# A change to a kernel

A Trainium2 kernel in raw Bass. Each change is traced through the code before it is run; then its result is given, and at the end why.

## The inputs

From the reference program:

~~~python
kernel_name = 'mk_gps_d1_gnn_r8_0aa927'
~~~

The reference program's inputs, by name, type and shape:

~~~text
x: float32 [6250, 256]
src: int32 [200000]
dst: int32 [200000]
L0_gnn_W: float32 [256, 256]
L0_gnn_attn_fc: float32 [4, 128]
L0_gnn_ln_gamma: float32 [256]
L0_gnn_ln_beta: float32 [256]
L0_gnn_ffn_w: float32 [256, 256]
L0_gnn_ffn_b: float32 [256]
L0_mix_Wqkv: float32 [768, 256]
L0_mix_bqkv: float32 [768]
L0_mix_Wproj: float32 [256, 256]
L0_mix_bproj: float32 [256]
L0_mix_temperature: float32 [1, 8, 1, 1]
L0_ffn_gamma: float32 [256]
L0_ffn_beta: float32 [256]
L0_ffn_Wr: float32 [256, 8]
L0_ffn_br: float32 [8]
L0_ffn_W1: float32 [8, 256, 512]
L0_ffn_b1: float32 [8, 512]
L0_ffn_W2: float32 [8, 512, 256]
L0_ffn_b2: float32 [8, 256]
~~~

## The kernel

This version passes the check below. Parts that the changes do not touch are left out, as marked.

~~~python
import math
from contextlib import ExitStack
import numpy as np
import concourse.bass as bass
from concourse import mybir
F32 = mybir.dt.float32
I32 = mybir.dt.int32
BF16 = mybir.dt.bfloat16
ALU = mybir.AluOpType
ACT = mybir.ActivationFunctionType
AX = mybir.AxisListType
P = 128
N = 6250
C = 256
E = 200000
NT = -(-N // P)
# ... lines 17 to 20 left out
MH, MD = 8, 32
# ... lines 22 to 26 left out
TAIL = MD // 2 + MD + 1
FCH = MAIN // P
HEAD2 = 64
# ... lines 30 to 35 left out
SORTED = 1
KEYS = 1 << SEQ
LEVELS = SEQ + 7
ROWBITS = 13
# ... lines 40 to 43 left out
U = 4
GE = U * P
NGR = -(-E // GE)
STEPS = -(-(NGR + NT - 1) // 4) * 4
LAPS = STEPS // 4
AGT = STEPS - NGR + 1
PLAN = 512
# ... lines 51 to 62 left out
SCALE = float(MD) ** 0.25
# ... lines 64 to 69 left out
class At:
    def __init__(self, lap, slot, per):
        self.lap, self.slot, self.per = lap, slot, per
    @property
    def n(self):
        return self.lap * self.per + self.slot
    def __add__(self, d):
        s = self.slot + d
        return At(self.lap + s // self.per, s % self.per, self.per)
    def fixed(self):
        return isinstance(self.lap, int)
    def inside(self, end):
        return not self.fixed() or self.n < end
    def after(self, n):
        return not self.fixed() or self.n >= n
class Order:
    def __init__(self, engine, sem, idle=None):
        self.engine, self.sem, self.idle, self.count = engine, sem, idle, 0
    def mark(self, instruction):
        instruction.then_inc(self.sem, 1)
        self.count = self.count + 1
    def settle(self, alone=True):
        self.engine.wait_ge(self.sem, self.count)
        if self.idle is not None and alone:
            self.engine.sem_inc(self.idle, 1)
    def then(self, instruction, alone=True):
        self.mark(instruction)
        self.settle(alone)
# ... lines 98 to 103 left out
def _build(nc, t, ctx):
# ... lines 105 to 118 left out
    ident = sb("ident", [P, P])
# ... lines 120 to 139 left out
    tables = sb("tables", [97, PLAN], I32)
    istep, gslot, gneed, first_step = (tables[p:p + 1, :] for p in (0, 32, 64, 96))
# ... lines 142 to 144 left out
    col_step = sb("col_step", [P, PLAN, U], I32)
    row_step = sb("row_step", [P, PLAN, U])
# ... lines 147 to 164 left out
    key = [carve(KEYS), carve(KEYS)]
# ... lines 166 to 191 left out
    plan = carve(4, GE)
    planf = carve(2, 4, GE)
    start_b = carve(NGR)
    junk2 = carve(NGR)
    pc = carve(32)
# ... lines 197 to 204 left out
    feat_tail = carve(2, 2, HEAD2)
# ... lines 206 to 215 left out
    coef = carve(2)
# ... lines 217 to 229 left out
    both = carve(GT, XE)
    scan = carve(2, GT * XE)
    slot = carve(GT, XE)
# ... lines 233 to 279 left out
    pbank = [ctx.enter_context(nc.psum_tensor(f"bank{i}", [P, 512], F32)) for i in range(8)]
# ... lines 281 to 297 left out
    qkn_done = sem("qkn_done")
# ... lines 299 to 307 left out
    s_pint = sem("s_pint")
    s_pT = sem("s_pT")
    s_pTc = sem("s_pTc")
    s_plan = sem("s_plan")
    s_dmax = sem("s_dmax")
    s_dmax_all = sem("s_dmax_all")
    s_rowtab = sem("s_rowtab")
# ... lines 315 to 426 left out
    def alone(engine, s, value):
        engine.wait_ge(s, value)
        engine.sem_inc(idle, 1)
    block = ctx.enter_context(nc.Block())
    @block.sync
    def _(sp):
        sp.wait_ge(s_vconst, 1)
        sp.dma_start(key[0][0:EP, 0:EF].bitcast(I32), t["src"].rearrange("(p f) -> p f", p=EP)).then_inc(s_edges_in, 16)
        sp.dma_start(key[1][0:EP, 0:EF].bitcast(I32), t["dst"].rearrange("(p f) -> p f", p=EP)).then_inc(s_edges_in, 16)
        def store_tile(a):
            rows = bass.ds(a.n * P, P)
            sp.wait_ge(proj_copied, a.n + 1)
            sp.dma_start(table[rows, :], whs[:, a.slot, :]).then_inc(st_out[a.slot], 16)
            sp.wait_ge(qkn_done, a.n + 1)
# ... lines 441 to 451 left out
        sp.dma_start(sorted_dram.rearrange("(p g) e -> p (g e)", p=P), key[SORTED][:, :].bitcast(I32)).then_inc(s_sorted_out, 16)
        for i in range(2):
            sp.wait_ge(st_out[i], 48 * ((NT + 1 - i) // 2))
        sp.wait_ge(s_plan, 1)
        sp.dma_start(w_proj[:, :, :], t["WprojT"].rearrange("(c p) n -> p c n", p=P)).then_inc(s_w3, 16)
        def load_k(pair, j, s):
# ... lines 458 to 462 left out
            sp.dma_start(unit_in[:, s, :], kv_dram[bass.ds((4 * j + s) * P, P), pair, :]).then_inc(unit_loaded[s], 16)
        def load_q(q, s):
# ... lines 465 to 468 left out
            sp.dma_start(unit_in[:, s, 0:2 * XD], q_dram[bass.ds(q * P, P), s * 2 * XD:(s + 1) * 2 * XD]).then_inc(unit_loaded[s], 16)
        def store_mix(q):
            sp.wait_ge(mix_copied, q + 1)
            sp.dma_start(mix_dram[bass.ds(q * P, P), :], mixo[:, :]).then_inc(mix_stored, 16)
        early = [(dst[:, :, :], t[name].rearrange("(c p) n -> p c n", p=P), s_w4) for dst, name in ((ffw, "ffn_w"), (wr, "Wr"))]
        early += [(dst[:, :], t[name].partition_broadcast(P), s_w4)
                  for dst, name in ((ff_b, "ffn_b"), (b_proj, "bproj"))]
        early += [(dst[:, :], t[name].rearrange("(c p) -> p c", p=P), s_w4) for dst, name in ((gn_g, "ln_gamma"), (gn_b, "ln_beta"), (gm, "gamma"), (bt, "beta"))]
        early += [(br[0:XE, :], t["br"].rearrange("(n a) -> n a", a=1), s_w4)]
        early += [(w2[:, e, :, :], t["W2"][e].rearrange("(c p) n -> p c n", p=P), s_w4e) for e in range(XE)]
        for pair in range(PAIRS):
# ... lines 480 to 485 left out
            for dst, src, loaded in early[pair::PAIRS]:
                sp.dma_start(dst, src, allow_slow_non_contiguous=True).then_inc(loaded, 16)
# ... lines 488 to 505 left out
        def load_residual(g):
# ... lines 507 to 510 left out
            dst = own(g, g_b)
            sp.dma_start(dst[:, 0:GT - 1, :], t["x"][g * TOK:g * TOK + full, :].rearrange("(a p) n -> p a n", p=P)).then_inc(x4_loaded[g % 2], 16)
            rest = P if g < NG - 1 else LAST
            sp.dma_start(dst[0:rest, GT - 1, :], t["x"][g * TOK + full:g * TOK + full + rest, :]).then_inc(x4_loaded[g % 2], 16)
# ... lines 515 to 529 left out
        def load_first(b):
            for n in range(BOFF[b], BOFF[b] + 3):
# ... lines 532 to 536 left out
                r = sp.value_load(tile_r[0:1, n:n + 1].bitcast(I32), min_val=0, max_val=XE * SEG[b] - P)
                sp.dma_start(x_t[:, n % 3, :], xs_dram[b][bass.ds(r, P), :]).then_inc(xs_in[n % 3], 16)
# ... lines 539 to 583 left out
    def _(pool):
        o = Order(pool, pord_s, idle)
        o.mark(pool.memset(ident[:], 0.0))
        o.settle()
        o.mark(pool.affine_select(out=ident[:], in_=ident[:], compare_op=ALU.not_equal, fill=1.0, base=0,
# ... lines 589 to 591 left out
        o.settle()
# ... lines 593 to 598 left out
        o.settle()
# ... lines 600 to 612 left out
        o.settle()
        pool.sem_inc(s_const, 2)
        n = 0
        for dst, src in (
# ... lines 617 to 623 left out
        ):
            pool.dma_start(dst, src).then_inc(s_w, 16)
# ... lines 626 to 630 left out
        for h in range(GH):
            for part, col in ((1, h), (0, GH + h)):
                pool.dma_start(a_blk[GD * (h % 2):GD * (h % 2) + GD, h // 2, col:col + 1],
# ... lines 634 to 636 left out
        o.then(pool.tensor_scalar(fac[:, 0:MH], fac[:, 0:MH], SCALE * SCALE, None, ALU.mult))
        o.then(pool.memset(fac[:, MH:2 * MH], SCALE))
# ... lines 639 to 656 left out
            norms(At(i, 0, 2))
            norms(At(i, 1, 2))
        o.count = base + 2 * PER * (NT // 2 - 1)
        for n in range(NT - 3, NT):
            norms(At(n // 2, n % 2, 2))
        pool.wait_ge(s_dmax, 1)
        pool.partition_all_reduce(dmax[:], mxs[:], P, bass.bass_isa.ReduceOp.max).then_inc(s_dmax_all, 1)
        pool.wait_ge(s_sorted_out, 16)
        pool.wait_ge(s_pidx, 1)
# ... lines 666 to 673 stand in the diff
            if k.after(4):
                alone(pool, gathered[k.slot], 16 * U * k.lap)
            pool.tensor_copy(ixbuf[:, k.slot, :].bitcast(I32), col_step[:, bass.ds(k.n, 1), :].rearrange("p a u -> p (a u)")).then_inc(idx_ready, 1)
        def gather(k):
            if k.after(4):
                free = pool.value_load(first_step[0:1, bass.ds(k.n - 3, 1)], min_val=1, max_val=STEPS)
            if (k + 1).inside(NGR):
                take_index(k + 1)
# ... lines 682 to 684 left out
            for u in range(U):
                pool.indirect_dma_start(G[:, k.slot, u, :], None, table,
                                        bass.IndirectOffsetOnAxis(ap=ixbuf[:, k.slot, u:u + 1].bitcast(I32), axis=0)
# ... lines 688 to 690 left out
        def report(k):
            pool.wait_ge(gathered[k.slot], 16 * U * (k.lap + 1))
            pool.sem_inc(landed, 1)
# ... lines 694 to 696 left out
        with pool.Fori(1, NGR // 4) as i:
            for s in range(4):
                gather(At(i, s, 4))
        for s in range(NGR % 4):
            gather(At(NGR // 4, s, 4))
        report(At(NGR // 4, NGR % 4 - 1, 4))
# ... lines 703 to 705 left out
        pool.partition_all_reduce(mxs[:], dmax[:], P, bass.bass_isa.ReduceOp.max).then_inc(s_mall, 1)
# ... lines 707 to 723 left out
        def prepare(g, part):
# ... lines 725 to 732 left out
            if part == 8:
                b = tiles_of[g * GT]
                pool.wait_ge(routed, g + 1)
                for i in range(GT * g, GT * (g + 1)):
                    for k in range(2):
                        pool.indirect_dma_start(xs_dram[b], bass.IndirectOffsetOnAxis(ap=slots[:, k, i:i + 1].bitcast(I32), axis=0),
                                                agg[:, i, 0:C], None).then_inc(scattered, 16)
        def clear_ends(b):
            pool.wait_ge(listed, b + 1)
            for e in range(XE):
                pool.indirect_dma_start(xs_dram[b], bass.IndirectOffsetOnAxis(ap=zidx[:, b, e:e + 1].bitcast(I32), axis=0),
                                        zeros[:, :], None).then_inc(scattered, 16)
        def gather_rows(i):
# ... lines 746 to 753 left out
            for k in range(2):
                pool.indirect_dma_start(yg[:, s, k, :], None, y_dram[b],
                                        bass.IndirectOffsetOnAxis(ap=places[:, k, i:i + 1].bitcast(I32), axis=0)).then_inc(yg_in[s], 16)
        for g, part in ((0, 0), (1, 0), (0, 2), (0, 3), (1, 2), (1, 3), (0, 8), (1, 8)):
# ... lines 758 to 768 left out
    def _(act):
# ... lines 770 to 772 left out
        def load_x(a):
            if a.after(2):
                act.wait_ge(xn_done, a.n - 1)
            if a.fixed() and a.n == NT - 1:
                act.dma_start(xb[0:LAST, a.slot, :], t["x"][(NT - 1) * P:N, :]).then_inc(x_loaded[a.slot], 16)
            else:
                act.dma_start(xb[:, a.slot, :], t["x"][bass.ds(a.n * P, P), :]).then_inc(x_loaded[a.slot], 16)
# ... lines 780 to 798 left out
        def squares(a):
# ... lines 800 to 803 left out
            act.activation(sq[:, s, 0:C], pbank[2 + s][:, 0:C], ACT.Square, scale=SCALE)
            act.activation(sq[:, s, C:2 * C], pbank[2 + s][:, C:2 * C], ACT.Square).then_inc(sq_done, 1)
        def scaled(a, part):
# ... lines 807 to 811 left out
            for h in range(MH):
                out = qs[:, s, h * XD:h * XD + MD] if part == 0 else kvs[:, s, h // 2, (h % 2) * XD:(h % 2) * XD + MD]
                j = part * MH + h
                ins = act.activation(out, pbank[2 + s][:, j * MD:(j + 1) * MD], ACT.Copy, scale=rfac[:, s, j:j + 1])
            o.mark(ins)
            if part == 1:
                o.settle()
                x = XD - MD
                q2 = qs[:, s, :].rearrange("p (h d) -> p h d", d=XD)
                act.activation(q2[:, :, MD:XD], q2[:, :, 0:x], ACT.Copy)
                act.activation(over(kvs[:, s, 0, :], [[KVW, PAIRS], [XD, 2], [1, x]], MD),
                               over(kvs[:, s, 0, :], [[KVW, PAIRS], [XD, 2], [1, x]]), ACT.Copy).then_inc(qkn_done, 1)
        def copy_proj(a):
# ... lines 825 to 830 left out
            act.activation(sd_tab[:, bass.ds(a.n, 1), :].rearrange("p a n -> p (a n)"), pbank[6 + s][:, C:WIDTH1], ACT.Copy).then_inc(proj_copied, 1)
        def tile1(a):
            squares(a)
            if a.inside(NT - 1):
# ... lines 835 to 837 left out
            if a.inside(NT - 3):
                load_x(a + 3)
            if a.inside(NT - 1):
# ... lines 841 to 844 left out
            if a.inside(NT - 3):
# ... lines 846 to 866 left out
        for part in range(2):
            scaled(At(NT // 2, 0, 2), part)
        act.wait_ge(s_plan, 1)
        act.wait_ge(s_rowtab, 1)
        def copy_oht(k):
# ... lines 872 to 874 left out
            i = act.value_load(istep[0:1, bass.ds(k.n, 1)], min_val=0, max_val=AGT - 1)
            o.mark(act.activation(rowt[:, s, :], row_pl[:, bass.ds(i, 1), :, :].rearrange("p a b n -> p (a b n)"), ACT.Copy))
            act.wait_ge(rows_made, k.n + 1)
            o.mark(act.activation(away[:, s % 2, :], pbank[0][:, :], ACT.Abs, bias=minus_p[:, 0:1]))
            o.settle()
            act.sem_inc(rows_taken, 1)
            act.activation(OHT[:, s, :, :].rearrange("p u n -> p (u n)"), away[:, s % 2, :], ACT.Relu, scale=-1.0, bias=ones[:, 0:1]).then_inc(oht_done, 1)
        def exps(k):
# ... lines 883 to 885 left out
            act.activation(Gw[:, k.slot % 2, :, C:TW], eb[:, k.slot % 2, 2, :].rearrange("p (u h) -> p u h", u=U), ACT.Exp).then_inc(w_done, 1)
        def lap(i, mode="", q=None):
            for s in range(4):
                k = At(i, s, 4)
                if (k + 3).inside(STEPS):
# ... lines 891 to 893 left out
                if (k + 1).inside(STEPS):
# ... lines 895 to 899 left out
        def copy_yst(q):
            act.wait_ge(y_made, 4 * q + 4)
            for p0 in (0, 64):
                o.mark(act.activation(ysT[p0:p0 + V1, :], pbank[7][p0:p0 + V1, :], ACT.Copy))
            o.settle()
            act.sem_inc(yst_copied, 1)
# ... lines 906 to 929 left out
        for pair in range(PAIRS):
# ... lines 931 to 942 left out
            for p0 in (MAIN, MAIN + HEAD2):
                o.mark(act.activation(kvT[:, p0:p0 + HEAD2], pbank[6][:, 0:HEAD2], ACT.Copy))
            o.settle()
            act.sem_inc(kvt_copied, 1)
# ... lines 947 to 962 left out
        act.wait_ge(w_done, STEPS)
        act.sem_inc(s_act3_end, 1)
# ... lines 965 to 967 left out
        def copy_transposed(g, ph):
            for j in range(4):
# ... lines 970 to 973 left out
                o.settle()
                act.sem_inc(tr_copied, 1)
        def copy_logits(g):
# ... lines 977 to 980 left out
            o.settle()
            act.sem_inc(log_copied, 1)
# ... lines 983 to 996 left out
        def load_tile(n):
            b = batch_of[n]
            r = act.value_load(tile_r[0:1, n:n + 1].bitcast(I32), min_val=0, max_val=XE * SEG[b] - P)
            act.wait_ge(xt_made4, n - 2)
            act.dma_start(x_t[:, n % 3, :], xs_dram[b][bass.ds(r, P), :]).then_inc(xs_in[n % 3], 16)
# ... lines 1002 to 1009 left out
        def take_w1(n):
            if n == 0 or batch_of[n] != batch_of[n - 1]:
                act.wait_ge(listed, batch_of[n] + 1)
            e = act.value_load(tile_e[0:1, n:n + 1].bitcast(I32), min_val=0, max_val=XE - 1)
            if n >= 2:
                act.wait_ge(h_done, n - 1)
            act.activation(w1_t[:, n % 2, :], w1[:, bass.ds(e, 1), :].rearrange("p a n -> p (a n)"), ACT.Copy).then_inc(w1_taken, 1)
        act.wait_ge(eps_ask, 1)
        act.activation(den[:, :, :], den[:, :, :], ACT.Exp).then_inc(eps_done, 1)
        for g, part in ((0, 2), (1, 2), (0, 5), (1, 5), (0, 7), (1, 7)):
# ... lines 1020 to 1025 left out
        o.settle()
# ... lines 1027 to 1042 left out
    def _(dve):
        o = Order(dve, vord_s)
        o.mark(dve.memset(key[0][:, :].bitcast(I32), PADKEY))
        o.mark(dve.memset(key[1][:, :].bitcast(I32), 0))
        o.settle()
        dve.sem_inc(s_vconst, 1)
# ... lines 1049 to 1051 left out
        neg3 = neg_big[:, :].rearrange("p (u n) -> p u n", u=U)
# ... lines 1053 to 1056 left out
        o.settle()
        o.mark(dve.memset(row_pl[:, :, 0, 0:GH], BIG))
        dve.wait_ge(s_const, 2)
        o.mark(dve.memset(pc[:, 0:1], 1.0))
        o.settle()
        for j in range(7):
            o.then(dve.tensor_scalar(flipi[:, 0:1], flip[:, 0:1].bitcast(I32), j, 1, ALU.logical_shift_right, ALU.bitwise_and))
            o.then(dve.tensor_copy(pc[:, 10:11], flipi[:, 0:1]))
            o.then(dve.tensor_scalar(pc[:, 1 + j:2 + j], pc[:, 10:11], -2.0, 1.0, ALU.mult, ALU.add))
        o.mark(dve.memset(pc[:, 8:9], 1.0))
        o.settle()
        o.then(dve.tensor_tensor(pc[:, 16:24], pc[:, 1:9], pc[:, 0:8], ALU.mult))
        dve.wait_ge(s_edges_in, 32)
        k0 = key[0][0:EP, 0:EF].bitcast(I32)
        k1 = key[1][0:EP, 0:EF].bitcast(I32)
        o.then(dve.tensor_scalar(k0, k0, ROWBITS, KEYTOP, ALU.logical_shift_left, ALU.bitwise_or))
        o.then(dve.tensor_tensor(k0, k0, k1, ALU.bitwise_or))
        turns = [0]
        def sum_squares():
            turns[0] += 1
            while due_sums and due_sums[0][0] <= turns[0]:
# ... lines 1078 to 1083 left out
                dve.tensor_reduce(rsum[:, s, :], sq[:, s, :].rearrange("p (h d) -> p h d", d=MD), AX.X, ALU.add).then_inc(sums_done, 1)
        cur = 0
        def compare(bit, updown):
            nonlocal cur
            a, b = key[cur][:, :], key[1 - cur][:, :]
# ... lines 1089 to 1101 left out
            o.settle()
            cur = 1 - cur
        def swap32():
            nonlocal cur
            o.mark(dve.transpose(key[1 - cur][:, :], key[cur][:, :]))
            sum_squares()
            o.settle()
# ... lines 1109 to 1112 left out
        for m in range(SEQ, LEVELS + 1):
            if m == 17 or m == 18:
                dst = 0
            else:
                dst = 1 - cur
            o.then(dve.tensor_scalar(key[dst][:, :], key[cur][:, :], pc[:, 16 + m - SEQ:17 + m - SEQ], None, ALU.mult))
            cur = dst
            for bit in range(m - SEQ - 1, 4, -1):
                assert cur == 0
                w = 32 << (bit - 5)
                for p0 in range(0, P, w):
                    p1 = p0 ^ w
                    o.mark(dve.tensor_copy(key[1][p0:p0 + w, :], key[0][p1:p1 + w, :]))
                o.settle()
                for p0 in range(0, P, w):
                    op = ALU.max if p0 & w else ALU.min
                    o.mark(dve.tensor_tensor(key[0][p0:p0 + w, :], key[0][p0:p0 + w, :], key[1][p0:p0 + w, :], op))
                o.settle()
# ... lines 1131 to 1137 left out
        assert cur == SORTED and not due_sums
        dve.sem_inc(s_sorted, 1)
        per_row = KEYS // GE
        o.then(dve.tensor_reduce(lows[:, 0, :], key[SORTED][:, :].rearrange("p (g e) -> p g e", g=per_row), AX.X, ALU.min))
        o.then(dve.tensor_scalar(lows[:, 1, :].bitcast(I32), lows[:, 0, :].bitcast(I32), ROWBITS + 7, 63, ALU.logical_shift_right, ALU.bitwise_and))
        o.then(dve.tensor_copy(lows[:, 0, :], lows[:, 1, :].bitcast(I32)))
        o.then(dve.tensor_tensor(lows[:, 0, :], lows[:, 0, :], lows[:, 2, :], ALU.add))
        spots = planf[:, 0, 0, :].rearrange("p (q g) -> p q g", g=per_row)
        o.then(dve.tensor_tensor(spots, ident[:, :].unsqueeze(2).to_broadcast([P, P, per_row]),
                                 lows[:, 0, :].unsqueeze(1).to_broadcast([P, P, per_row]), ALU.mult))
        dve.sem_inc(s_firsts_b, 1)
# ... lines 1149 to 1151 left out
        dve.sem_inc(s_dmax, 1)
        dve.wait_ge(s_firsts_b, 2)
        o.then(dve.tensor_copy(start_b[:, :], pbank[0][:, 0:NGR]))
        o.then(dve.memset(start_b[:, 0:1], 0.0))
        o.mark(dve.tensor_copy(first_step[:, 0:NGR], start_b[96:97, :]))
        for b in range(4):
            o.then(dve.tensor_scalar(junk2[:, :], start_b[:, :], dsp[:, b:b + 1], None, ALU.is_le, ALU.add, accum_out=pc[:, b:b + 1]))
        o.then(dve.tensor_scalar(pc[:, 0:4], pc[:, 0:4], -1.0, None, ALU.add))
        o.then(dve.tensor_copy(pidx[:, :], pc[:, 0:4]))
        o.mark(dve.tensor_scalar(pc[:, 12:16], pc[:, 0:4], 1.0, None, ALU.add))
        o.then(dve.tensor_scalar(lows[:, 1, :].bitcast(I32), pidx[:, :], 3, None, ALU.bitwise_and))
        o.mark(dve.tensor_copy(pc[:, 16:20], lows[:, 1, :].bitcast(I32)))
        o.then(dve.tensor_tensor(pc[:, 4:8], dsp[:, 0:4], pc[:, 0:4], ALU.subtract))
# ... lines 1165 to 1170 stand in the diff
        o.mark(dve.tensor_copy(row_tab[:, :, 0:GH], sd_tab[:, :, GH:2 * GH]))
        o.then(dve.tensor_tensor(sh, sd_tab[:, :, GH:2 * GH], dmax[:].unsqueeze(1).to_broadcast([P, NT, GH]), ALU.add))
        o.then(dve.scalar_tensor_tensor(sh, sh, 0.2, sh, ALU.mult, ALU.max))
        scratch = planf[:, 1, :, :].rearrange("p b e -> p (b e)")
        part, rest = scratch[:, 0:NT * 8].rearrange("p (t n) -> p t n", t=NT), scratch[:, NT * 8:NT * 16].rearrange("p (t n) -> p t n", t=NT)
        pb = scratch[:, NT * 16:NT * 20].bitcast(BF16).rearrange("p (t n) -> p t n", t=NT)
        o.then(dve.tensor_copy(rest, rs2))
        for j in range(3):
            o.then(dve.tensor_copy(pb, rest))
            o.mark(dve.tensor_copy(row_pl[:, 0:NT, j + 1, 0:GH], pb[:, :, 0:GH]))
# ... lines 1181 to 1232 stand in the diff
        def one_hot(k):
            s = k.slot
            if k.after(4):
                dve.wait_ge(agg_made, k.n - 3)
# ... lines 1237 to 1248 stand in the diff
                dve.wait_ge(w_done, k.n - 1)
            o.then(dve.tensor_tensor(z, ps[:, :, 0:GH], G[:, bass.ds(slot, 1), :, C:TW].rearrange("p a u n -> p (a u) n"), ALU.add))
# ... lines 1251 to 1259 stand in the diff
                              G[:, bass.ds(slot, 1), :, 0:C].rearrange("p a u (h d) -> p (a u) h d", h=GH), over_h, ALU.mult).then_inc(gw_done, 1)
        def row_tile(k):
            return dve.value_load(istep[0:1, bass.ds(k.n, 1)], min_val=0, max_val=AGT - 1)
        def add(k, i):
            dve.wait_ge(agg_made, k.n + 1)
            if k.after(1):
                alone(dve, agg_added, k.n)
            row = agg[:, bass.ds(i, 1), :].rearrange("p a n -> p (a n)")
            dve.tensor_tensor(row, row, pbank[1 + k.slot % 2][:, 0:TW], ALU.add).then_inc(agg_added, 1)
        def features(unit, s, loads, used):
            dve.wait_ge(unit_loaded[s], 16 * loads)
            used()
            f, ft = feat[:, s % 2, :, :], feat_tail[:, s % 2, :, :]
            x = unit_in[:, s, :]
            h = MD // 2
            dve.tensor_tensor(f.rearrange("p h (d i) -> p h d i", i=MD), over(x, [[XD, 2], [0, h], [1, MD]]),
                              over(x, [[XD, 2], [1, h], [1, MD]]), ALU.mult).then_inc(feat_done, 1)
            dve.tensor_tensor(ft[:, :, 0:h], over(x, [[XD, 2], [1, h]]), over(x, [[XD, 2], [1, h]], h), ALU.mult).then_inc(feat_done, 1)
            dve.tensor_copy(ft[:, :, h:h + MD], over(x, [[XD, 2], [1, MD]])).then_inc(feat_done, 1)
# ... lines 1279 to 1294 left out
            features(NT * PAIRS + 4 * q + s, s, per_pair * PAIRS + q + 1, used)
        def normalise_y(q):
            dve.wait_ge(untr_made, q + 1)
            y3 = over(pbank[6][:, :], [[64, MH], [1, V1]])
            o.then(dve.reciprocal(yrec[:, :], y3[:, :, 0]))
            if not isinstance(q, int) or q > 0:
                dve.wait_ge(yt_made, q)
            o.then(dve.tensor_tensor(ysb[:, :].rearrange("p (h d) -> p h d", h=MH), y3[:, :, 1:V1],
# ... lines 1303 to 1317 stand in the diff
                    one_hot(k + 3)
        def q_extra(q):
            def extra(s):
                q_features(q, s)
                if s == 1 and not (isinstance(q, int) and q == 0):
                    normalise_y(q - 1)
            return extra
# ... lines 1325 to 1331 stand in the diff
            lap(l0, lambda s: k_features(pair, 0, s))
            base = o.count
            per = 4 * STEP
            with dve.Fori(1, KL - 1) as j:
                o.laps(j - 1, base, per)
                lap(j + l0, lambda s: k_features(pair, j, s))
            o.count = base + per * (KL - 2)
            lap(l0 + KL - 1, lambda s: k_features(pair, KL - 1, s) if s == 0 else None)
            for half_ in range(2):
                dve.wait_ge(kvc_made, 2 * pair + half_ + 1)
                if half_ == 0:
                    for c in range(FCH):
                        src = over(pbank[7][:, :], [[HEAD2, 2], [1, V1]], c * P)
                        o.mark(dve.tensor_scalar(kvm[:, 2 * pair:2 * pair + 2, c, :], src, coef[:, 0:1] if c == 0 else 1.0 / N, None, ALU.mult))
                else:
                    for p0 in (0, HEAD2):
                        o.mark(dve.tensor_scalar(kv_tail[p0:p0 + TAIL, pair, p0:p0 + V1], pbank[7][p0:p0 + TAIL, p0:p0 + V1], coef[p0:p0 + TAIL, 1:2], None, ALU.mult))
                o.settle()
                dve.sem_inc(kvc_copied, 1)
# ... lines 1351 to 1366 left out
        dve.wait_ge(agg_added, STEPS)
        o.then(dve.tensor_reduce(dmax[:], zmax[:].rearrange("p u h -> p h u"), AX.X, ALU.max))
        dve.sem_inc(s_edges_end, 1)
# ... lines 1370 to 1372 left out
        def variance(g, src, scale, shift):
            m = mv[:, g % 2, :, :]
            for j in range(GT):
                o.mark(dve.bn_stats(st[:, j, :], src[:, j, :]))
            o.settle()
            for j in range(GT):
                o.mark(dve.bn_aggr(m[:, j, :], st[:, j, :]))
            o.settle()
            o.then(dve.tensor_scalar(m[:, :, 1], m[:, :, 1], scale, shift, ALU.mult, ALU.add))
            dve.sem_inc(var_ready, 1)
        def norm(g, ph, src, dst):
            dve.wait_ge(rstd_ready, turn(g, ph) + 1)
            for j in range(GT):
                o.mark(dve.tensor_scalar(dst[:, j, :], src[:, j, :], mv[:, g % 2, j, 0:1], rs[:, g % 2, j:j + 1], ALU.subtract, ALU.mult))
            o.settle()
# ... lines 1388 to 1394 left out
        def prepare(g, part):
# ... lines 1396 to 1398 left out
            if part == 0:
# ... lines 1400 to 1402 left out
                o.settle()
# ... lines 1404 to 1406 left out
            if part == 1:
                norm(g, 0, xg, gc)
                dve.sem_inc(tr_ready, 1)
            if part == 3:
# ... lines 1411 to 1418 left out
                dve.sem_inc(x1_ready, 1)
                variance(g, gb, 1.0 + LN_EPS, LN_EPS * LN_EPS)
            if part == 4:
                xn2 = agg[:, tiles, 0:C]
                norm(g, 1, gb, xn2)
                dve.sem_inc(tr_ready, 1)
            if part == 6:
# ... lines 1426 to 1434 left out
                o.settle()
                if g == NG - 1:
                    o.mark(dve.tensor_scalar(ma[:, GT - 1, :], ma[:, GT - 1, :], edge[:, 3:4], None, ALU.mult))
                    o.mark(dve.tensor_scalar(mb[:, GT - 1, :], mb[:, GT - 1, :], edge[:, 3:4], None, ALU.mult))
                    o.settle()
                o.then(dve.tensor_tensor(both[:, :, :], ma, mb, ALU.add))
                dve.sem_inc(mask_ready, 1)
                o.then(dve.tensor_tensor(w[:, :, 0], r2[:, :, 0], r1[:, :, 0], ALU.subtract))
                dve.sem_inc(rexp_ask, 1)
# ... lines 1444 to 1448 left out
            if part == 8:
# ... lines 1450 to 1454 left out
                while d < GT:
                    o.mark(dve.tensor_tensor(vb[:, d:GT, :], va[:, d:GT, :], va[:, 0:GT - d, :], ALU.add))
                    o.mark(dve.tensor_copy(vb[:, 0:d, :], va[:, 0:d, :]))
                    o.settle()
                    va, vb = vb, va
                    d *= 2
                o.then(dve.tensor_tensor(slot[:, :, :], va, total, ALU.subtract))
# ... lines 1462 to 1473 left out
                o.settle()
                dve.sem_inc(routed, 1)
# ... lines 1476 to 1478 left out
        def make_list(b):
            padded, shifted, step = few[:, 1, :], few[:, 2, :].bitcast(I32), few[:, 3, :]
            o.mark(dve.tensor_scalar(few[:, 6, :], seg_end[:, :], minus_p[:, 0:1], None, ALU.subtract))
            o.then(dve.tensor_tensor(few[:, 0, :], seg_end[:, :], seg_at[:, :], ALU.subtract))
            o.mark(dve.tensor_copy(zidx[:, b, :].bitcast(I32), few[:, 6, :]))
            o.then(dve.tensor_scalar(shifted, few[:, 0, :], float(P - 1), None, ALU.add))
            o.then(dve.tensor_scalar(shifted, shifted, 7, None, ALU.logical_shift_right))
# ... lines 1486 to 1490 left out
            while d < XE:
                o.mark(dve.tensor_tensor(eb_[:, d:XE], ea[:, d:XE], ea[:, 0:XE - d], ALU.add))
                o.mark(dve.tensor_copy(eb_[:, 0:d], ea[:, 0:d]))
                o.settle()
# ... lines 1495 to 1508 left out
            dve.sem_inc(listed, 1)
            nt = GT * (BATCHES[b][1] - BATCHES[b][0])
            t0 = GT * BATCHES[b][0]
            o.then(dve.tensor_tensor(few[:, 7, :], ea, padded, ALU.subtract))
            o.then(dve.tensor_scalar(few[:, 7, :], few[:, 7, :], float(P), None, ALU.mult))
            o.then(dve.tensor_tensor(few[:, 7, :], few[:, 7, :], seg_at[:, :], ALU.subtract))
# ... lines 1515 to 1520 left out
            dve.sem_inc(placed, 1)
        def second(n):
# ... lines 1523 to 1525 left out
            e = dve.value_load(tile_e[0:1, n:n + 1].bitcast(I32), min_val=0, max_val=XE - 1)
# ... lines 1527 to 1529 left out
            dve.tensor_tensor(y_t[:, s, :], pbank[6 + n % 2][:, 0:C], b2[:, bass.ds(e, 1), :].rearrange("p a n -> p (a n)"), ALU.add).then_inc(ye_done, 1)
# ... lines 1531 to 1537 left out
        o.settle()
        dve.sem_inc(s_fold, 1)
# ... lines 1540 to 1547 left out
        o.settle()
        dve.sem_inc(s_fold, 1)
# ... lines 1550 to 1553 left out
        o.then(dve.tensor_tensor(den[:, :, :], mxs[:].unsqueeze(1).to_broadcast([P, NT, GH]), row_tab[:, :, GH:2 * GH], ALU.subtract))
        dve.sem_inc(eps_ask, 1)
# ... lines 1556 to 1559 left out
        for g, part in ((0, 0), (0, 1), (1, 0), (1, 1), (0, 3), (0, 4), (1, 3), (1, 4), (0, 6), (0, 8), (0, 7), (1, 6), (1, 8)):
# ... lines 1561 to 1581 left out
    def _(pe):
# ... lines 1583 to 1589 left out
        def transpose_x(a):
# ... lines 1591 to 1594 left out
            for c in range(2):
                ins = pe.transpose(pbank[s][:, c * P:(c + 1) * P], xn[:, s, c * P:(c + 1) * P], ident[:])
            ins.then_inc(xt_made, 1)
        def project(a):
            s = a.slot
            pe.wait_ge(xt_copied, a.n + 1)
            if a.after(2):
                pe.wait_ge(qkn_done, a.n - 1)
                pe.wait_ge(proj_copied, a.n - 1)
            row = last_row if a.fixed() and a.n == NT - 1 else ones
            for bank, w, width, bias in ((2, w_qk, 2 * C, b_qk), (4, w_v, MH * V1, b_v), (6, w_h, WIDTH1, None)):
# ... lines 1606 to 1612 left out
                if bank == 4 and a.inside(NT - 1):
# ... lines 1614 to 1617 left out
        transpose_x(At(0, 0, 2))
        pe.wait_ge(s_prep_done, 1)
        tile1(At(0, 0, 2))
        tile1(At(0, 1, 2))
        with pe.Fori(1, NT // 2 - 1) as i:
            tile1(At(i, 0, 2))
            tile1(At(i, 1, 2))
        for n in range(NT - 3, NT):
            tile1(At(n // 2, n % 2, 2))
# ... lines 1627 to 1645 stand in the diff
            for bnk, w in ((5, MAIN), (6, HEAD2)):
                z = zero_b[:].unsqueeze(1).to_broadcast([P, 4, P]) if w == MAIN else zero_b[:, 0:w]
                pe.matmul(pbank[bnk][:, 0:w], zero_b[:], z, start=True, stop=False, skip_group_check=True)
        def spread_rows(k):
            if k.after(1):
                pe.wait_ge(rows_taken, k.n)
            one = ident_b[:, bass.ds(k.lap, 1)].to_broadcast([P, P])
            pe.matmul(pbank[0][:, :], one, rows_b[:, k.slot, :], start=True, stop=True).then_inc(rows_made, 1)
        def row_scores(k):
# ... lines 1655 to 1659 left out
            out = pbank[1 + h][:, 512 - U * w:512]
            pe.matmul(out, ones_b[:], neg_big[:], start=True, stop=False, skip_group_check=True)
            for u in range(U):
# ... lines 1663 to 1666 left out
        def sum_rows(k):
# ... lines 1668 to 1672 left out
            for u in range(U):
                ins = pe.matmul(pbank[1 + h][:, 0:TW], OH[:, s, u, :], Gw[:, h, u, :], start=(u == 0), stop=(u == U - 1))
            ins.then_inc(agg_made, 1)
        def kv_part(pair, j, s):
            pe.wait_ge(feat_done, 3 * (NT * pair + 4 * j + s + 1))
            for hh in range(2):
                v1 = unit_in[:, s, 2 * XD + hh * V1:2 * XD + (hh + 1) * V1]
                for bnk, f in ((5, feat[:, s % 2, hh, :]), (6, feat_tail[:, s % 2, hh, :])):
                    ins = pe.matmul(pbank[bnk][HEAD2 * hh:HEAD2 * hh + V1, 0:MAIN if bnk == 5 else HEAD2], v1, f,
                                    start=False, stop=False, skip_group_check=True)
            ins.then_inc(kv_parts, 1)
        def kv_turn(pair):
# ... lines 1685 to 1687 left out
            for c in range(4):
                ins = pe.transpose(pbank[7][:, c * P:(c + 1) * P], kvT[:, c * P:(c + 1) * P], ident[:])
            ins.then_inc(kvc_made, 1)
            pe.wait_ge(kvc_copied, 2 * pair + 1)
            pe.transpose(pbank[7][:, 0:P], kvT[:, MAIN:MAIN + 2 * HEAD2], ident[:]).then_inc(kvc_made, 1)
        def ft_part(q, s):
            first = isinstance(q, int) and q == 0
            pe.wait_ge(feat_done, 3 * (NT * PAIRS + 4 * q + s + 1))
            for j in range(3):
# ... lines 1697 to 1699 left out
                for x in range(4 if j < 2 else 1):
                    src = feat[:, s % 2, j, x * P:(x + 1) * P] if j < 2 else feat_tail[:, s % 2, :, :].rearrange("p h n -> p (h n)")
                    ins = pe.transpose(pbank[3 + j][:, x * P:(x + 1) * P], src, ident[:])
                ins.then_inc(ft_made, 1)
        def y_part(q, s):
# ... lines 1705 to 1708 left out
            pe.matmul(out[0:HEAD2 + V1, :], kv_tail[:, s, :], featT[:, s % 2, 2 * FCH, :], start=True, stop=False, skip_group_check=True)
            for c in range(FCH):
                for hh in range(2):
                    ins = pe.matmul(out[HEAD2 * hh:HEAD2 * hh + V1, :], kvm[:, 2 * s + hh, c, :], featT[:, s % 2, hh * FCH + c, :],
                                    start=False, stop=(c == FCH - 1), skip_group_check=True)
            ins.then_inc(y_made, 1)
        def tail_part(q, s):
            if s == 0:
# ... lines 1717 to 1719 left out
                for j in range(4):
                    ins = pe.transpose(pbank[6][:, j * P:j * P + 64 + V1], ysT[0:64 + V1, j * P:(j + 1) * P], ident[0:64 + V1, 0:64 + V1])
                ins.then_inc(untr_made, 1)
            if s == 1:
                pe.wait_ge(y_done, q + 1)
                for c in range(2):
                    ins = pe.transpose(pbank[6][:, c * P:(c + 1) * P], ysb[:, c * P:(c + 1) * P], ident[:])
# ... lines 1727 to 1732 left out
        def lap(i, extra=None, middle=None):
            for s in range(4):
                k = At(i, s, 4)
                if (k + 3).inside(STEPS):
# ... lines 1737 to 1740 left out
                if (k + 2).inside(STEPS):
# ... lines 1742 to 1773 left out
        pe.wait_ge(agg_made, STEPS)
        pe.sem_inc(s_pe3_end, 1)
        pe.wait_ge(s_w4, 16 * S4_LOADS)
        pe.wait_ge(mix_copied, NT)
        pe.wait_ge(agg_added, STEPS)
        def transposes(g, ph):
            pe.wait_ge(tr_ready, turn(g, ph) + 1)
            for j in range(4):
# ... lines 1782 to 1784 left out
                for jj in range(min(2, GT - 2 * j)):
                    for c in range(2):
                        src = agg[:, g * GT + 2 * j + jj, c * P:(c + 1) * P] if ph else own(g, g_c)[:, 2 * j + jj, c * P:(c + 1) * P]
                        ins = pe.transpose(pbank[j % 2][:, (2 * c + jj) * P:(2 * c + jj + 1) * P], src, ident[:])
                ins.then_inc(tr_made, 1)
        def prepare(g, part):
# ... lines 1791 to 1813 left out
            if part == 6:
# ... lines 1815 to 1818 left out
                for j in range(GT):
                    ins = pe.transpose(pbank[2][:, j * XE:(j + 1) * XE], lT[0:XE, j, :], ident[0:XE, 0:XE])
                ins.then_inc(log_made, 1)
            if part == 8:
                pe.wait_ge(mask_ready, g + 1)
                src = both[:, :, :].rearrange("p a e -> p (a e)")
                pe.matmul(pbank[2][:, 64:64 + GT * XE], tri[:, :], src, start=True, stop=True, skip_group_check=True)
                pe.matmul(pbank[2][:, 128:128 + GT * XE], ones[:, :], src, start=True, stop=True, skip_group_check=True).then_inc(rank_made, 1)
        def turn_tile(n):
# ... lines 1828 to 1831 left out
            for c in range(2):
                ins = pe.transpose(pbank[3][:, c * P:(c + 1) * P], x_t[:, s, c * P:(c + 1) * P], ident[:])
# ... lines 1834 to 1844 left out
        def second(n):
            if n == 0 or batch_of[n] != batch_of[n - 1]:
                pe.wait_ge(listed, batch_of[n] + 1)
            e = pe.value_load(tile_e[0:1, n:n + 1].bitcast(I32), min_val=0, max_val=XE - 1)
# ... lines 1849 to 1851 left out
            for c in range(4):
                ins = pe.matmul(pbank[6 + n % 2][:, 0:C], h_t[:, n % 2, c, :], w2[:, bass.ds(e, 1), c, :].rearrange("p a n -> p (a n)"),
# ... lines 1854 to 1862 left out
        for g, part in ((0, 2), (0, 3), (1, 2), (1, 3), (0, 5), (0, 6), (1, 5), (0, 8), (1, 6), (1, 8)):
# ... lines 1864 to 1883 left out
INPUTS = ("x", "src", "dst", "W", "WT", "attn_fc", "ln_gamma", "ln_beta", "ffn_w", "ffn_b", "WqkvT", "bqkv",
          "WprojT", "bproj", "temp", "gamma", "beta", "Wr", "br", "W1x", "W2", "b2")
def kernel(**inputs):
# ... lines 1887 to 1903 left out
    t["out"] = nc.dram_tensor("out", (N, C), F32, kind="ExternalOutput").ap()
# ... lines 1905 to 1907 left out
~~~

## The check

Each version is built for the chip and then run in the instruction-level simulator with its race detector on. The run must end, and the outputs must be finite and agree with the reference within bounds. A version can fail by a data race, a semaphore race, a deadlock, NaN or inf, wrong values, a read of memory that it has not written, or a refusal by the build. The simulator fills memory that was never written with NaN and refuses most reads of bytes that still belong to an earlier tile.

## Change 1, to the kernel above

~~~diff
--- before.py
+++ after.py
@@ -666,8 +666,7 @@
         for b in range(4):
             pool.indirect_dma_start(plan[:, b, :].bitcast(I32), None, sorted_dram,
                                     bass.IndirectOffsetOnAxis(ap=pidx[:, b:b + 1], axis=0)).then_inc(s_pgather, 16)
-        pool.wait_ge(s_plan, 1)
-        pool.wait_ge(s_rowtab, 1)
+        pool.wait_ge(s_pTc, 4)
         for i in range(2):
             pool.wait_ge(st_out[i], 48 * ((NT + 1 - i) // 2))
         def take_index(k):
@@ -1165,6 +1164,18 @@
         o.then(dve.tensor_scalar(pc[:, 8:12], pc[:, 4:8], float(P), None, ALU.mult))
         o.then(dve.tensor_scalar(pc[:, 4:8], pc[:, 4:8], float(AGT - 1), None, ALU.min))
         dve.sem_inc(s_pidx, 1)
+        cols = planf[:, 0, :, :].rearrange("p b e -> p (b e)")
+        ki0 = key[0][:, :].bitcast(I32)
+        o.then(dve.tensor_scalar(ki0, key[SORTED][:, :].bitcast(I32), (1 << ROWBITS) - 1, None, ALU.bitwise_and))
+        o.then(dve.tensor_copy(cols, ki0))
+        dve.sem_inc(s_pint, 1)
+        def steps_from(part):
+            for b in range(4):
+                n = 4 * part + b
+                dve.wait_ge(s_pT, n + 1 + part)
+                src = pbank[n % 4][:, :].rearrange("p (u k) -> p k u", u=U)
+                dst = (row_step if part else col_step)[:, :, :].rearrange("p (k b) u -> p b k u", b=4)[:, b, :, :]
+                dve.tensor_copy(dst, src).then_inc(s_pTc, 1)
         dve.wait_ge(s_dmax_all, 1)
         rs2 = row_tab[:, :, :]
         sh = row_tab[:, :, GH:2 * GH]
@@ -1181,52 +1192,39 @@
             o.mark(dve.tensor_copy(row_pl[:, 0:NT, j, GH:2 * GH], pb[:, :, GH:2 * GH]))
             o.then(dve.tensor_copy(part, pb))
             o.then(dve.tensor_tensor(rest, rest, part, ALU.subtract))
+        steps_from(0)
+        dve.wait_ge(s_pT, 5)
+        for p in (0, 32, 64):
+            dve.tensor_copy(tables[p:p + 1, :].rearrange("p (k b) -> p b k", b=4), pbank[4][p:p + 1, :].rearrange("p (b k) -> p b k", b=4)).then_inc(s_pTc, 1)
         dve.wait_ge(s_pgather, 64)
         pk = plan[:, :, :].rearrange("p b e -> p (b e)").bitcast(I32)
-        cols = planf[:, 0, :, :].rearrange("p b e -> p (b e)")
-        rws = planf[:, 1, :, :].rearrange("p b e -> p (b e)")
-        ki0 = key[0][:, :].bitcast(I32)
-        ki1 = key[1][:, :].bitcast(I32)
-        o.then(dve.tensor_scalar(ki0, key[SORTED][:, :].bitcast(I32), (1 << ROWBITS) - 1, None, ALU.bitwise_and))
-        o.mark(dve.tensor_scalar(ki1, pk, ROWBITS, (1 << ROWBITS) - 1, ALU.logical_shift_right, ALU.bitwise_and))
-        o.settle()
-        o.mark(dve.tensor_copy(cols, ki0))
-        o.mark(dve.tensor_copy(rws, ki1))
-        o.settle()
+        o.then(dve.tensor_scalar(pk, pk, ROWBITS, (1 << ROWBITS) - 1, ALU.logical_shift_right, ALU.bitwise_and))
         for b in range(4):
-            o.mark(dve.tensor_scalar(planf[:, 1, b, :], planf[:, 1, b, :], pc[:, 8 + b:9 + b], None, ALU.subtract))
+            o.mark(dve.tensor_scalar(planf[:, 1, b, :], plan[:, b, :].bitcast(I32), pc[:, 8 + b:9 + b], None, ALU.subtract))
         o.settle()
         dve.sem_inc(s_pint, 1)
         o.mark(dve.tensor_copy(rows_b[:, :, :], planf[:, 1, :, :]))
         o.mark(dve.tensor_copy(ident_b[:, :], ident[:, :]))
-        for part in range(2):
-            for b in range(4):
-                n = 4 * part + b
-                dve.wait_ge(s_pT, n + 1)
-                src = pbank[n % 4][:, :].rearrange("p (u k) -> p k u", u=U)
-                dst = (row_step if part else col_step)[:, :, :].rearrange("p (k b) u -> p b k u", b=4)[:, b, :, :]
-                dve.tensor_copy(dst, src).then_inc(s_pTc, 1)
-        dve.wait_ge(s_pT, 9)
-        for p in (0, 32, 64):
-            dve.tensor_copy(tables[p:p + 1, :].rearrange("p (k b) -> p b k", b=4), pbank[4][p:p + 1, :].rearrange("p (b k) -> p b k", b=4)).then_inc(s_pTc, 1)
-        dve.wait_ge(s_pTc, 11)
         dve.wait_ge(qkn_done, NT)
         for i in range(2):
             dve.wait_ge(st_out[i], 48 * ((NT + 1 - i) // 2))
-        o.then(dve.memset(coef[:, 0:1], 1.0 / N))
-        o.mark(dve.memset(coef[0:MD, 0:1], 0.5 / N))
+        o.mark(dve.memset(coef[:, 0:1], 1.0 / N))
         h = MD // 2
         for p0 in (0, HEAD2):
             o.mark(dve.memset(coef[p0 + MD:p0 + HEAD2, 1:2], SCALE ** 4 / N))
             o.mark(dve.memset(coef[p0:p0 + MD, 1:2], SCALE ** 2 / N))
-            o.settle()
-            o.mark(dve.memset(coef[p0 + MD:p0 + MD + h, 1:2], SCALE ** 2 / N))
-            o.mark(dve.memset(coef[p0:p0 + h, 1:2], 1.0 / N))
-        o.then(dve.memset(feat_tail[:, :, :, :], 0.0))
-        o.mark(dve.memset(feat_tail[:, :, :, TAIL - 1:TAIL], 1.0))
+        o.mark(dve.memset(feat_tail[:, :, :, :], 0.0))
         o.mark(dve.memset(kv_tail[:, :, :], 0.0))
         o.mark(dve.memset(zeros[:, :], 0.0))
         o.mark(dve.memset(ysT[:, :], 0.0))
+        o.settle()
+        o.mark(dve.memset(coef[0:MD, 0:1], 0.5 / N))
+        for p0 in (0, HEAD2):
+            o.mark(dve.memset(coef[p0 + MD:p0 + MD + h, 1:2], SCALE ** 2 / N))
+            o.mark(dve.memset(coef[p0:p0 + h, 1:2], 1.0 / N))
+        o.mark(dve.memset(feat_tail[:, :, :, TAIL - 1:TAIL], 1.0))
+        steps_from(1)
+        dve.wait_ge(s_pTc, 11)
         o.settle()
         dve.sem_inc(s_plan, 1)
         dve.sem_inc(s_rowtab, 1)
@@ -1237,12 +1235,13 @@
             dve.tensor_tensor(OH[:, s, :, :], iota_f[:].unsqueeze(1).to_broadcast([P, U, P]),
                               row_step[:, bass.ds(k.n, 1), :].rearrange("p a u -> p (a u)").unsqueeze(2).to_broadcast([P, U, P]),
                               ALU.is_equal).then_inc(oh_done, 1)
-        def scores(k):
+        def group_of(k):
+            return (dve.value_load(gslot[0:1, bass.ds(k.n, 1)], min_val=0, max_val=3),
+                    dve.value_load(gneed[0:1, bass.ds(k.n, 1)], min_val=1, max_val=NGR))
+        def scores(k, slot, need):
             s, h = k.slot, k.slot % 2
             ps = pbank[1 + h][:, 512 - 8 * U:512].rearrange("p (u n) -> p u n", u=U)
             z, lk, e = (eb[:, h, j, :].rearrange("p (u n) -> p u n", u=U) for j in range(3))
-            need = dve.value_load(gneed[0:1, bass.ds(k.n, 1)], min_val=1, max_val=NGR)
-            slot = dve.value_load(gslot[0:1, bass.ds(k.n, 1)], min_val=0, max_val=3)
             dve.wait_ge(landed, need)
             dve.wait_ge(s_made, k.n + 1)
             if k.after(2):
@@ -1251,9 +1250,8 @@
             o.then(dve.scalar_tensor_tensor(lk, z, 0.2, z, ALU.mult, ALU.max))
             o.mark(dve.tensor_tensor(zmax[:], zmax[:], lk, ALU.max))
             dve.tensor_tensor(e, lk, ps[:, :, GH:2 * GH], ALU.subtract).then_inc(z_done, 1)
-        def weigh(k):
+        def weigh(k, slot):
             h = k.slot % 2
-            slot = dve.value_load(gslot[0:1, bass.ds(k.n, 1)], min_val=0, max_val=3)
             dve.wait_ge(w_done, k.n + 1)
             over_h = Gw[:, h, :, C:TW].unsqueeze(3).to_broadcast([P, U, GH, GD])
             dve.tensor_tensor(Gw[:, h, :, 0:C].rearrange("p u (h d) -> p u h d", h=GH),
@@ -1303,15 +1301,18 @@
                                      yrec[:, :].unsqueeze(2).to_broadcast([P, MH, MD]), ALU.mult))
             dve.sem_inc(y_done, 1)
         def lap(i, extra=None):
+            slot = group_of(At(i, 0, 4))[0]
             for s in range(4):
                 k = At(i, s, 4)
-                weigh(k)
+                weigh(k, slot)
+                if (k + 1).inside(STEPS):
+                    slot, need = group_of(k + 1)
                 if k.after(1):
                     tile = row_tile(k + -1)
                 if extra is not None:
                     extra(s)
                 if (k + 1).inside(STEPS):
-                    scores(k + 1)
+                    scores(k + 1, slot, need)
                 if k.after(1):
                     add(k + -1, tile)
                 if (k + 3).inside(STEPS):
@@ -1325,7 +1326,7 @@
         one_hot(At(0, 0, 4))
         one_hot(At(0, 1, 4))
         one_hot(At(0, 2, 4))
-        scores(At(0, 0, 4))
+        scores(At(0, 0, 4), *group_of(At(0, 0, 4)))
         STEP = 3
         for pair in range(PAIRS):
             l0 = pair * KL
@@ -1627,19 +1628,19 @@
         pe.wait_ge(proj_copied, NT)
         pe.wait_ge(s_firsts_b, 1)
         pe.matmul(pbank[0][:, 0:NGR], ones[:, :], planf[:, 0, 0, 0:NGR], start=True, stop=True).then_inc(s_firsts_b, 1)
-        pe.wait_ge(s_pint, 1)
         for part in range(2):
+            pe.wait_ge(s_pint, part + 1)
             for b in range(4):
-                n = 4 * part + b
-                if n >= 4:
-                    pe.wait_ge(s_pTc, n - 3)
+                if part:
+                    pe.wait_ge(s_pTc, b + 1)
                 for u in range(U):
-                    ins = pe.transpose(pbank[n % 4][:, u * P:(u + 1) * P], planf[:, part, b, u * P:(u + 1) * P], ident[:])
+                    ins = pe.transpose(pbank[b][:, u * P:(u + 1) * P], planf[:, part, b, u * P:(u + 1) * P], ident[:])
                 ins.then_inc(s_pT, 1)
-        for b in range(4):
-            for p, col in ((0, 4), (32, 16), (64, 12)):
-                ins = pe.matmul(pbank[4][p:p + 1, b * P:(b + 1) * P], pc[:, col + b:col + b + 1], ident[:], start=True, stop=True)
-        ins.then_inc(s_pT, 1)
+            if part == 0:
+                for b in range(4):
+                    for p, col in ((0, 4), (32, 16), (64, 12)):
+                        ins = pe.matmul(pbank[4][p:p + 1, b * P:(b + 1) * P], pc[:, col + b:col + b + 1], ident[:], start=True, stop=True)
+                ins.then_inc(s_pT, 1)
         pe.wait_ge(s_plan, 1)
         pe.wait_ge(s_rowtab, 1)
         def open_kv():
~~~

### Trace

1. Hunks in order.
- Pool gather entry: the waits `s_plan` and `s_rowtab` become `pool.wait_ge(s_pTc, 4)`.
- DVE: `cols`, `ki0` and the first `sem_inc(s_pint, 1)` move up, behind `s_pidx`. `steps_from(part)` is defined there.
- DVE: `steps_from(0)` and the `tables` copies move before the `s_pgather` wait. `pk` is shifted in place and the subtract reads `plan`. A second `s_pint` increment appears. The memsets are regrouped and now precede `steps_from(1)`.
- DVE: the `gslot`/`gneed` loads move into `group_of`, and `scores` and `weigh` take values.
- PE: `s_pint` is waited per part, and the `pbank[4]` table matmuls move between the parts.

2. Counts of `s_pT`. PE part 0 gives 1, 2, 3, 4, the table group gives 5, and part 1 gives 6 to 9. `steps_from(0)` waits `n + 1 + part` = 1 to 4. The tables wait for 5. `steps_from(1)` has n = 4..7 and part = 1, so it waits for 6 to 9. These agree.

3. Counts of `s_pTc`. Part 0 copies give 1 to 4, tables 5 to 7, part 1 copies 8 to 11. PE part 1 waits `b + 1`, which is the copy that drained bank b. DVE waits for 11 at the end, and 4+3+4 = 11. All increments come from DVE in its own order, so the counts hold. For a deadlock: PE part 0 needs only the first `s_pint`, and DVE posts the second only after consuming part 0 and waiting for `s_pgather`, whose gathers pool issues without waiting for PE. No cycle forms.

4. Pool starts at `s_pTc >= 4`. Which data does `gather` read? `col_step` is complete after the four part 0 copies, since b = 0..3 covers `(k b)`. `first_step` is written before `s_pidx`, under a mark settled by the next `o.then`, and pool waited for `s_pidx`. `table` is covered by the retained `st_out` waits. Rows 0, 32 and 64 of `tables` may be written by DVE while pool reads row 96, which is disjoint. Whether `G` or `ixbuf` shares bytes with the carved `plan`/`planf` is left out.

5. `planf[:, 0]` is written by `cols`. Its earlier reader is PE's `ones` matmul on `planf[:, 0, 0, 0:NGR]`. DVE passed `dve.wait_ge(s_firsts_b, 2)` before that write, and that matmul makes the second increment. `pbank[0]` was drained into `start_b` by an `o.then` before the first `s_pint`. `ki0` writes `key[0]` while the store of the sorted keys reads `key[1]`. The old write of `key[1]` is gone. Buffers are clean here.

6. `pk` in place: a raw-bit shift and mask with the same pattern in and out, after `s_pgather >= 64`, settled. The subtract then reads int32 below 8192 with an fp32 `[P,1]` scalar, and the conversion is exact. It writes `planf[:, 1]`, whose scratch use ended in settled operations. PE reads it only after `s_pint >= 2`. Same numbers as before.

7. The table matmuls read `pc` columns 4 to 7, 12 to 15 and 16 to 19, with NGR = 391. All are written and settled before the first `s_pint`. `ident` is long ready. Bank 4 held the V projection of an even tile. PE has waited `proj_copied, NT`; the V copy itself stands in left-out lines.

8. Which reader still owns banks 0 to 3 when part 0 of PE starts? NT = 49, so the last tile is 48, slot 0, with its QK product in `pbank[2]`. ACT reads it in `scaled(At(NT // 2, 0, 2), part)`, through `act.activation(out, pbank[2 + s][:, ...], ACT.Copy, ...)`. Those two calls come after the ACT tile loop. `qkn_done` reaches 49 only at their end. `proj_copied` is a different semaphore, incremented in `copy_proj`; PE's `project` waits both separately.

9. PE's sequence after its last tile is `pe.wait_ge(proj_copied, NT)`, `pe.wait_ge(s_firsts_b, 1)`, the matmul, then `s_pint`. None is a wait for `qkn_done >= 49`. The last `project` waited `qkn_done >= 47`. So bank 2 protection must come through `s_pint`.

10. Old path: `s_pint` followed `dve.wait_ge(s_pgather, 64)`. Pool issues those gathers after `pool.wait_ge(s_sorted_out, 16)`. Sync stores the sorted keys after the `store_tile` code, and `store_tile` contains `sp.wait_ge(qkn_done, a.n + 1)`. The all-tile `st_out` waits directly follow that store, so all 49 tiles appear to be issued before it. The old `s_pint` thus implied `qkn_done >= 49`.

11. New path: the first `s_pint` depends on DVE's sort, `s_firsts_b >= 2` and two `o.then` operations. Could the sort imply tile 48's scaling? It contains `sum_squares`, which feeds `rsum` to pool's `norms` and then ACT. That makes `scaled(48)` a successor of the sums, not a predecessor of the sort's end. `s_dmax_all` is waited later and comes from pool, not ACT. `dve.wait_ge(qkn_done, NT)` stands far below. Lines 1149 to 1151 are left out; only a `qkn_done` wait there would help, and the later explicit wait suggests there is none.

12. Consequence at b = 2 of part 0: `pe.transpose(pbank[2][:, u*P:(u+1)*P], ...)` writes all 512 columns of bank 2. ACT's `scaled(48)` reads the same columns, and nothing printed orders them. The Trainium skill's PSUM page requires two engines on one bank and quadrant to be separated by semaphore. The timing may be benign because the sort is long, but no order exists. Bank 3 (tile 47) is probably finished by ACT program order before the last `copy_proj`.

13. Memsets before `steps_from(1)`: `coef`, `feat_tail`, `kv_tail`, `zeros` and `ysT` are now written while PE may still read `planf[:, 1]`. Some are carved, and the offsets are left out, so this remains a second possible race. Within DVE, the overlapping pairs (among them `coef[0:MD]` over `coef[:, 0:1]` and the `TAIL - 1` column over `feat_tail`) are still divided by `o.settle()`.

14. `group_of`: in `lap`, k = 4i uses the value loaded at entry; each later s uses the one loaded for k + 1 in the previous turn. At k = STEPS − 1 no new load occurs and `slot` is already that step's. `scores(0)` receives both values in order (slot, need). `tables` is complete after the wait for 11. The values are right.

15. Weighing: counts, values and build rules look sound. The first problem met is the lost transitive order between ACT's read of bank 2 for tile 48 and PE's part 0 transpose. The hidden offsets behind steps 4 and 13 add risk of the same kind. A data race is forecast, with doubt owing to lines 1149 to 1151.

Verdict before the run: it fails with a data race (chance of passing: 40 in 100).

### Result

The version failed with a data race.

~~~text
PsumBankConflict: PSUM bank conflict (core 0): PE WRITE(bank2) and the earlier Activation READ(bank2) both use PSUM bank 2, partitions 0-31, and nothing orders them: the earlier instruction is Activation instruction #1371 and engine PE is only synchronized with Activation instructions through #1355.
Prior Instruction I-2986 : ACT Activation out=[dt.float32@room_set+11942:[[29472, 128], [1, 32]]] in=[dt.float32@bank2_set+480:[[512, 128], [1, 32]], 0, dt.float32@room_set+13309:[[29472, 128], [1, 1]], 0] func=ActivationFunctionType.Copy  update:S[scalar_order]++1
Current Instruction I-20979 :  PE Matmult out=[dt.float32@bank2_set:[[512, 128], [1, 128]]] in=[dt.float32@ident_set:[[128, 128], [1, 128]], dt.float32@room_set+19584:[[29472, 128], [1, 128]]] start_tensor_calc=True stop_tensor_calc=True is_transpose=True tile_size=(128, 128) tile_position=(0, 0) 
~~~

## Trying a fix

Steps 8 to 12 found it: Activation #1371, I-2986, is `scaled` for tile 48 reading `pbank[2]`; PE, synchronized only through #1355, writes that bank in I-20979, the part 0 transpose. The earlier `s_pint` removed the order, so PE needs `qkn_done >= NT` itself.

~~~diff
--- before.py
+++ after.py
@@ -1627,4 +1627,5 @@
             tile1(At(n // 2, n % 2, 2))
         pe.wait_ge(proj_copied, NT)
+        pe.wait_ge(qkn_done, NT)
         pe.wait_ge(s_firsts_b, 1)
         pe.matmul(pbank[0][:, 0:NGR], ones[:, :], planf[:, 0, 0, 0:NGR], start=True, stop=True).then_inc(s_firsts_b, 1)
~~~

`qkn_done` reaches 49 after both calls of `scaled` for tile 48, so every part 0 transpose follows the bank 2 reads, and pool inherits the order through `s_pTc`. The sums that ACT needs are made during the sort, before DVE waits for this PE matmul, so no cycle is visible. The remaining risk is hidden carve offsets: gathers or memsets moved earlier may overlap `planf` or `plan`. Chance of passing: 77 in 100.

The patched version passed the check.

The passed run confirms that `pe.wait_ge(qkn_done, NT)` supplies the missing order and that no hidden fault failed the check; it was not run on a chip. The patch cures the fault with more order than needed: the wait also holds the bank 0 matmul, hence DVE's `start_b` work. A place after that matmul, before the part loop, should serve. No hunk was tested alone.

## Why change 1 failed

The rule is per bank and quadrant, not per column: the Trainium skill's PSUM page says that two engines in one bank and quadrant at once raise `PSUM_COLLISION`, and that colliding reads mostly return wrong data.

Before the change the order was likely transitive, from `qkn_done` through the sorted store, the gathers and DVE's `s_pgather` wait to `s_pint`; the `store_tile` calls are left out. On a chip harm needs PE's write to come before or during ACT's reads although the long sort precedes it, which was not tried.

The trace in hindsight. Steps 8 to 12 decided the case: the right bank, tile, reader and lost transitive order. Step 10 rested on left-out lines for the calls of `store_tile`, and step 11 on those before `s_dmax`; the run settles the latter, since the message reports no order between the read and the write. Step 11's "only a `qkn_done` wait there would help" is too narrow: any wait that itself follows ACT's reads, such as one for a store issued after `qkn_done`, would have served. Step 3's "without waiting for PE" holds for direct waits only: the gathers wait for `s_pidx`, which DVE posts after PE's bank 0 matmul, and no cycle comes of that. The doubts of step 4 (`G` and `ixbuf` against `plan` and `planf`) and step 13 (moved memsets) concern code that stands in the patched version too, so the checker found no race there under the added wait; that settles nothing about a chip. Step 12's guess about bank 3 is not tested by the patched version, whose wait for `qkn_done` orders tile 47's reads as well.

To carry over. When a semaphore increment is moved ahead of a wait, list what that wait implied transitively for every consumer, and check that every earlier access by another engine to the reused bytes, or in PSUM to the same bank and quadrant whatever the columns, is still ordered before the new write.
